# A change to a kernel

A Trainium2 kernel in Tile for eight cores. Each change is traced through the code before it is run; then its result is given, and at the end why.

## The inputs

From the reference program:

~~~python
kernel_name = 'mk_recurrent_d1_jaxref_r8_b58ba0'
_drawn_inputs = setup_float32
def setup_float32(seed: int=0):
    np.random.seed(seed)
    _w = jnp.asarray
    def _L0_attn_setup():
        import jax, jax.numpy as jnp
        import numpy as np
        EMBED_DIM = 256
        NUM_HEADS = 32
        HEAD_DIM = EMBED_DIM // NUM_HEADS
        BATCH = 2
        SEQ_LEN = 256
        key = jax.random.key(0)
        ks = jax.random.split(key, 5)
        scale = 1.0 / np.sqrt(EMBED_DIM)
        x = jax.random.normal(ks[0], (BATCH, SEQ_LEN, EMBED_DIM), dtype=jnp.float32)
        Wq = jax.random.normal(ks[1], (EMBED_DIM, EMBED_DIM), dtype=jnp.float32) * scale
        Wk = jax.random.normal(ks[2], (EMBED_DIM, EMBED_DIM), dtype=jnp.float32) * scale
        Wv = jax.random.normal(ks[3], (EMBED_DIM, EMBED_DIM), dtype=jnp.float32) * scale
        Wo = jax.random.normal(ks[4], (EMBED_DIM, EMBED_DIM), dtype=jnp.float32) * scale
        return {'x': x, 'Wq': Wq, 'Wk': Wk, 'Wv': Wv, 'Wo': Wo}
    _L0_attn_in = _L0_attn_setup()
    def _L0_ffn_setup():
        import jax, jax.numpy as jnp
        import numpy as np
        N_GROUP = 8
        TOPK_GROUP = 3
        TOP_K = 6
        ROUTED_SCALE = 1.0
        key = jax.random.key(0)
        ks = jax.random.split(key, 8)
        B, S, H, I, E = (2, 256, 256, 128, 32)
        SI = 2 * I
        s = 0.02
        return {'hidden_states': jax.random.normal(ks[0], (B, S, H), jnp.float32), 'gate_weight': jax.random.normal(ks[1], (E, H), jnp.float32) * s, 'w1': jax.random.normal(ks[2], (E, I, H), jnp.float32) * s, 'w2': jax.random.normal(ks[3], (E, H, I), jnp.float32) * s, 'w3': jax.random.normal(ks[4], (E, I, H), jnp.float32) * s, 'sw1': jax.random.normal(ks[5], (SI, H), jnp.float32) * s, 'sw2': jax.random.normal(ks[6], (H, SI), jnp.float32) * s, 'sw3': jax.random.normal(ks[7], (SI, H), jnp.float32) * s}
    _L0_ffn_in = _L0_ffn_setup()
    _d = {'L0_attn_x': _L0_attn_in['x'], 'L0_attn_Wq': _L0_attn_in['Wq'], 'L0_attn_Wk': _L0_attn_in['Wk'], 'L0_attn_Wv': _L0_attn_in['Wv'], 'L0_attn_Wo': _L0_attn_in['Wo'], 'L0_ffn_gate_weight': _L0_ffn_in['gate_weight'], 'L0_ffn_w1': _L0_ffn_in['w1'], 'L0_ffn_w2': _L0_ffn_in['w2'], 'L0_ffn_w3': _L0_ffn_in['w3'], 'L0_ffn_sw1': _L0_ffn_in['sw1'], 'L0_ffn_sw2': _L0_ffn_in['sw2'], 'L0_ffn_sw3': _L0_ffn_in['sw3']}
    _x0 = _d['L0_attn_x']
    _d['L0_attn_x'] = jax.random.normal(jax.random.fold_in(jax.random.key(0), 1), (8, 512, 256), dtype=_x0.dtype)
    del _x0
    return _d
def setup_float32(seed=0):
    import zlib
    import numpy as np
    out = dict(_drawn_inputs(seed))
    spreads = {}
    factors = {'L0_attn_Wq': 7.196,
     'L0_attn_Wk': 7.267,
     'L0_attn_Wv': 7.167,
     'L0_attn_Wo': 7.189,
     'L0_ffn_gate_weight': 8.0,
     'L0_ffn_w1': 8.0,
     'L0_ffn_w2': 8.0,
     'L0_ffn_w3': 8.0,
     'L0_ffn_sw1': 7.606,
     'L0_ffn_sw2': 7.551,
     'L0_ffn_sw3': 7.53}
    for name, (base, spread) in spreads.items():
        noise = np.random.default_rng([zlib.crc32(name.encode()), seed]).standard_normal(out[name].shape)
        drawn = base * np.exp(spread * noise) if base else spread * noise
        out[name] = jnp.asarray(drawn.astype(out[name].dtype))
    for name, factor in factors.items():
        out[name] = (out[name] * factor).astype(out[name].dtype)
    return out
def setup_inputs():
    return {k: jnp.asarray(v).astype(jnp.bfloat16) for k, v in setup_float32(0).items()}
~~~

## The kernel

This version passes the check below. Lines that stand in the diff are not repeated here, as marked.

~~~python
import numpy as np
import concourse.bass as bass
import concourse.tile as tile
from concourse import mybir
from concourse.masks import make_identity
BF = mybir.dt.bfloat16
F32 = mybir.dt.float32
F32R = mybir.dt.float32r
ALU = mybir.AluOpType
ACT = mybir.ActivationFunctionType
X = mybir.AxisListType.X
GROUPS = [list(range(8))]
ALL = ("core_a", "core_b", "hbm")
def input_shard_spec():
    return {
        "L0_attn_x": (ALL, None, None),
        "L0_ffn_w1": (ALL, None, None),
# ... lines 18 to 323 stand in the diff
~~~

## The check

Each version is built for the chip and then run in the instruction-level simulator with its race detector on. The run must end, and the outputs must be finite and agree with the reference within bounds. A version can fail by a data race, a semaphore race, a deadlock, NaN or inf, wrong values, a read of memory that it has not written, or a refusal by the build. The simulator fills memory that was never written with NaN and refuses most reads of bytes that still belong to an earlier tile. Tile gives a tile its slot at its first write; tiles of one tag take their slots in the order in which the code first writes them, while other ready work may be reordered; a deadlock over slots is found when the kernel is built.

## Change 1, to the kernel above

~~~diff
--- before.py
+++ after.py
@@ -18,306 +18,347 @@
         "L0_ffn_w2": (ALL, None, None),
         "L0_ffn_w3": (ALL, None, None),
     }
+ENG = mybir.EngineType
 def kernel(tc: tile.TileContext, ins: dict, outs: list) -> None:
     nc = tc.nc
-    out = outs[0]
+    with tc.manual_schedule(engines={ENG.PE, ENG.Activation, ENG.DVE, ENG.Pool, ENG.SP}):
+        _body(tc, nc, ins, outs[0])
+def _body(tc, nc, ins, out):
+    from contextlib import ExitStack
     x_d = ins["L0_attn_x"]
     act = nc.scalar.activation
     ISC = float(1.0 / np.sqrt(8.0))
-    from contextlib import ExitStack
+    V, P_, T = nc.vector, nc.gpsimd, nc.tensor
     with ExitStack() as st:
         sb = st.enter_context(tc.sbuf_pool(name="sb", bufs=1))
         wk = st.enter_context(tc.sbuf_pool(name="wk", bufs=3))
         dr = st.enter_context(tc.tile_pool(name="dr", bufs=1, space=bass.MemoryType.DRAM))
-        xb = sb.tile([128, 4, 256], BF, name="xb")
-        nc.sync.dma_start(out=xb[:], in_=x_d[0, :, :].rearrange("(p j) e -> p j e", j=4))
-        gw = sb.tile([32, 256], BF, name="gw")
-        nc.scalar.dma_start(out=gw[:], in_=ins["L0_ffn_gate_weight"][:, :])
-        w1n = sb.tile([128, 4, 256], BF, name="w1n")
-        w3n = sb.tile([128, 4, 256], BF, name="w3n")
-        w2n = sb.tile([128, 4, 2, 128], BF, name="w2n")
-        nc.sync.dma_start(out=w1n[:], in_=ins["L0_ffn_w1"].rearrange("e i h -> i e h"))
-        nc.scalar.dma_start(out=w3n[:], in_=ins["L0_ffn_w3"].rearrange("e i h -> i e h"))
-        nc.sync.dma_start(out=w2n[:], in_=ins["L0_ffn_w2"].rearrange("e (k p) i -> p e k i", p=128))
-        def load2(name, key, eng):
-            t = sb.tile([128, 2, 256], BF, name=name)
-            eng.dma_start(out=t[:], in_=ins[key].rearrange("(k p) f -> p k f", p=128))
-            return t
-        wq = load2("wq", "L0_attn_Wq", nc.scalar)
-        wkk = load2("wkk", "L0_attn_Wk", nc.sync)
-        wv = load2("wv", "L0_attn_Wv", nc.scalar)
-        wo = load2("wo", "L0_attn_Wo", nc.sync)
-        sw1 = load2("sw1", "L0_ffn_sw1", nc.scalar)
-        sw3 = load2("sw3", "L0_ffn_sw3", nc.sync)
-        sw2 = load2("sw2", "L0_ffn_sw2", nc.scalar)
-        ident = sb.tile([128, 128], BF, name="ident")
-        make_identity(nc, ident[:])
-        ones = sb.tile([128, 128], BF, name="ones")
-        nc.gpsimd.memset(ones[:], 1.0)
-        epst = sb.tile([128, 1], F32, name="epst")
-        nc.gpsimd.memset(epst[:], 1e-5)
-        wq32 = sb.tile([128, 2, 256], F32R, name="wq32")
-        wk32 = sb.tile([128, 2, 256], F32R, name="wk32")
-        nc.gpsimd.tensor_copy(out=wk32[:], in_=wkk[:])
-        nc.gpsimd.tensor_copy(out=wq32[:], in_=wq[:])
-        wsend = sb.tile([128, 4, 768], BF, name="wsend")
-        wall = [sb.tile([128, 8, 768], BF, name=f"wall{c}") for c in range(4)]
-        sws = sb.tile([128, 2, 2, 128], BF, name="sws")
-        sw1T = sb.tile([128, 2, 2, 128], BF, name="sw1T")
-        sw3T = sb.tile([128, 2, 2, 128], BF, name="sw3T")
-        sw2T = sb.tile([128, 2, 2, 128], BF, name="sw2T")
-        wvT = sb.tile([128, 2, 2, 128], BF, name="wvT")
-        gT = sb.tile([128, 2, 32], BF, name="gT")
-        xrT = sb.tile([128, 2, 512], BF, name="xrT")
-        xnT = sb.tile([128, 2, 512], BF, name="xnT")
-        xn = sb.tile([128, 4, 256], BF, name="xn")
-        xnr = sb.tile([128, 4, 256], F32R, name="xnr")
-        cebc = sb.tile([128, 32, 512], BF, name="cebc")
-        s_sb = sb.tile([128, 4, 256], BF, name="s_sb")
         ps_m = st.enter_context(tc.psum_pool(name="ps_m", bufs=2))
         ps_h = st.enter_context(tc.psum_pool(name="ps_h", bufs=2))
         ps_y = st.enter_context(tc.psum_pool(name="ps_y", bufs=2))
-        flip = [0]
-        def evac(o, i):
-            flip[0] ^= 1
-            if flip[0]:
-                nc.vector.tensor_copy(out=o, in_=i)
+        def S(name, shape, dt=BF):
+            return sb.tile(shape, dt, name=name)
+        gw = S("gw", [32, 256])
+        xb = S("xb", [128, 4, 256])
+        w1n = S("w1n", [128, 4, 256])
+        w3n = S("w3n", [128, 4, 256])
+        w2n = S("w2n", [128, 4, 2, 128])
+        wq, wkk, wv, wo, sw1, sw3, sw2 = [S(n, [128, 2, 256]) for n in ("wq", "wkk", "wv", "wo", "sw1", "sw3", "sw2")]
+        ident = S("ident", [128, 128])
+        zer = S("zer", [128, 256])
+        scr = S("scr", [128, 1], F32)
+        epst = S("epst", [128, 1], F32)
+        wsend = S("wsend", [128, 4, 768])
+        wall = [S(f"wall{c}", [128, 8, 768]) for c in range(4)]
+        sw1T, sw3T, sw2T, wvT = [S(n, [128, 2, 2, 128]) for n in ("sw1T", "sw3T", "sw2T", "wvT")]
+        cebc = S("cebc", [128, 32, 512])
+        s_sb = S("s_sb", [128, 4, 256])
+        pieces = [(0, 2), (2, 1), (3, 1)]
+        osb = [S(f"osb{i}", [128, n, 256]) for i, (j0, n) in enumerate(pieces)]
+        oall = [S(f"oall{i}", [128, 8, n, 256]) for i, (j0, n) in enumerate(pieces)]
+        ld = nc.sync.dma_start
+        ld(out=gw[:], in_=ins["L0_ffn_gate_weight"][:, :])
+        ld(out=xb[:], in_=x_d[0, :, :].rearrange("(p j) e -> p j e", j=4))
+        w1v = ins["L0_ffn_w1"].rearrange("e i h -> i e h")
+        w3v = ins["L0_ffn_w3"].rearrange("e i h -> i e h")
+        w2v = ins["L0_ffn_w2"].rearrange("e (k p) i -> p e k i", p=128)
+        for a, b in ((0, 1), (1, 4)):
+            ld(out=w1n[:, a:b], in_=w1v[:, a:b])
+            ld(out=w3n[:, a:b], in_=w3v[:, a:b])
+            for e in range(a, b):
+                ld(out=w2n[:, e], in_=w2v[:, e])
+        for t, key in ((wkk, "L0_attn_Wk"), (wq, "L0_attn_Wq"), (sw1, "L0_ffn_sw1"), (sw3, "L0_ffn_sw3"),
+                       (sw2, "L0_ffn_sw2"), (wv, "L0_attn_Wv"), (wo, "L0_attn_Wo")):
+            ld(out=t[:], in_=ins[key].rearrange("(k p) f -> p k f", p=128))
+        cc = st.enter_context(tc.collective(
+            replica_groups=GROUPS, shared_outs=[w[:] for w in wall] + [o[:] for o in oall], sems=7))
+        V.memset(zer[:], 0.0)
+        V.memset(scr[:], 1.0)
+        V.memset(epst[:], 1e-5)
+        act(out=scr[:], in_=scr[:], func=ACT.Ln)
+        make_identity(nc, ident[:])
+        wps = ps_m.tile([128, 256], F32, name="wps", tag="m")
+        for _ in range(10):
+            T.matmul(wps[:], zer[:, 0:128], zer[:], start=True, stop=True)
+        rr = [0]
+        def hp(shape, dt, name):
+            rr[0] += 1
+            k = rr[0] % 3
+            if k == 0:
+                return ps_m.tile(shape, dt, name=name, tag="m")
+            return ps_h.tile(shape, dt, name=name, tag=("h1", "h3")[k - 1])
+        def cp(eng, o, i):
+            if eng is nc.scalar:
+                eng.copy(out=o, in_=i)
             else:
-                nc.scalar.copy(out=o, in_=i)
-        def transposes(blocks, dst):
+                eng.tensor_copy(out=o, in_=i)
+        def transposes(blocks, dst, eng, name, alloc=None):
             n = len(blocks)
             w = blocks[0].shape[0]
-            p = ps_m.tile([128, n, w], BF, name="tp", tag="m")
+            p = (alloc or hp)([128, n, w], BF, name)
             for q, b in enumerate(blocks):
-                nc.tensor.transpose(p[:, q, :], b, ident[:w, :w])
-            evac(dst, p[:])
-        st6 = sb.tile([128, 4, 6], F32, name="st6")
-        mv = sb.tile([128, 4, 2], F32, name="mv")
-        for j in range(4):
-            nc.vector.bn_stats(out=st6[:, j, :], in_=xb[:, j, :])
-            nc.vector.bn_aggr(out=mv[:, j, :], in_=st6[:, j, :])
-        std = sb.tile([128, 4], F32, name="std")
-        act(out=std[:], in_=mv[:, :, 1], func=ACT.Sqrt, bias=epst[:])
-        rstd = sb.tile([128, 4], F32, name="rstd")
-        nc.vector.reciprocal(out=rstd[:], in_=std[:])
-        for j in range(4):
-            nc.vector.tensor_scalar(
-                out=xnr[:, j, :], in0=xb[:, j, :], scalar1=mv[:, j, 0:1], scalar2=rstd[:, j : j + 1],
-                op0=ALU.subtract, op1=ALU.mult)
-        for j in range(4):
-            nc.vector.tensor_scalar(
-                out=xn[:, j, :], in0=xb[:, j, :], scalar1=mv[:, j, 0:1], scalar2=rstd[:, j : j + 1],
-                op0=ALU.subtract, op1=ALU.mult)
-        with tc.collective(replica_groups=GROUPS, shared_outs=[w[:] for w in wall], sems=4) as cc:
-            incs = []
-            for c in range(4):
-                blocks = [w1n[:, c, k * 128 : (k + 1) * 128] for k in range(2)]
-                blocks += [w3n[:, c, k * 128 : (k + 1) * 128] for k in range(2)]
-                blocks += [w2n[:, c, k, :] for k in range(2)]
-                transposes(blocks, wsend[:, c, :].rearrange("p (q i) -> p q i", q=6))
-                incs.append(cc.remote_dma_broadcast_einops(
-                    wall[c][:], wsend[:, c, :], remote_sem=cc.sems[c], repeat="R p f -> S p R f"))
-            for c in range(4):
-                cc.wait_inc(cc.sems[c], incs[c], acquire=[wall[c][:]])
-        transposes([gw[:, 0:128], gw[:, 128:256]], gT[:])
+                T.transpose(p[:, q, :], b, ident[:w, :w])
+            cp(eng, dst, p[:])
+        def mp(shape, dt, name):
+            return ps_m.tile(shape, dt, name=name, tag="m")
+        gsm = S("gsm", [32, 1], F32)
+        V.tensor_reduce(out=gsm[:], in_=gw[:], axis=X, op=ALU.add)
+        V.tensor_scalar(out=gsm[:], in0=gsm[:], scalar1=-1.0 / 256, scalar2=None, op0=ALU.mult)
+        gc = S("gc", [32, 2, 256])
+        V.tensor_scalar(out=gc[:, 0, :], in0=gw[:], scalar1=gsm[:], scalar2=None, op0=ALU.add)
+        V.scalar_tensor_tensor(out=gc[:, 1, :], in0=gw[:], scalar=gsm[:], in1=gc[:, 0, :],
+                               op0=ALU.add, op1=ALU.subtract)
+        gT = S("gT", [128, 4, 32])
+        transposes([gc[:, v, k * 128 : (k + 1) * 128] for v in range(2) for k in range(2)], gT[:], nc.scalar, "gTp")
+        xrT = S("xrT", [128, 2, 512])
         for k in range(2):
             transposes([xb[:, j, k * 128 : (k + 1) * 128] for j in range(4)],
-                       xrT[:, k, :].rearrange("p (j t) -> p j t", j=4))
-        for k in range(2):
-            transposes([xn[:, j, k * 128 : (k + 1) * 128] for j in range(4)],
-                       xnT[:, k, :].rearrange("p (j t) -> p j t", j=4))
-        gs_ps = ps_m.tile([128, 32], F32, name="gs_ps", tag="m")
-        for k in range(2):
-            nc.tensor.matmul(gs_ps[:], ones[:], gT[:, k, :], start=(k == 0), stop=(k == 1))
-        gsum = sb.tile([128, 32], F32, name="gsum")
-        nc.vector.tensor_copy(out=gsum[:], in_=gs_ps[:])
-        lg_ps = ps_m.tile([128, 4, 32], F32, name="lg_ps", tag="m")
-        for j in range(4):
-            for k in range(2):
-                nc.tensor.matmul(lg_ps[:, j, :], xrT[:, k, j * 128 : (j + 1) * 128], gT[:, k, :],
-                                 start=(k == 0), stop=(k == 1))
-        L = sb.tile([128, 4, 32], F32, name="L")
-        for j in range(4):
-            nc.vector.scalar_tensor_tensor(
-                out=L[:, j, :], in0=gsum[:], scalar=mv[:, j, 0:1], in1=lg_ps[:, j, :],
-                op0=ALU.mult, op1=ALU.subtract)
-        nrstd = sb.tile([128, 4], F32, name="nrstd")
-        nc.vector.tensor_scalar(out=nrstd[:], in0=rstd[:], scalar1=-1.0, scalar2=None, op0=ALU.mult)
-        nc.vector.tensor_tensor(out=L[:], in0=L[:], in1=nrstd[:].unsqueeze(2).to_broadcast([128, 4, 32]), op=ALU.mult)
-        gm = sb.tile([128, 4, 8], F32, name="gm")
-        nc.vector.tensor_reduce(out=gm[:].rearrange("p j g -> p (j g)"),
-                                in_=L[:].rearrange("p j (g q) -> p (j g) q", q=4), axis=X, op=ALU.max)
-        g8 = sb.tile([128, 4, 8], F32, name="g8")
-        for j in range(4):
-            nc.vector.max(out=g8[:, j, :], in_=gm[:, j, :])
-        ind = sb.tile([128, 4, 8], F32, name="ind")
-        nc.vector.tensor_tensor(out=ind[:], in0=gm[:], in1=g8[:, :, 2:3].to_broadcast([128, 4, 8]), op=ALU.is_lt)
-        ml = sb.tile([128, 4, 32], F32, name="ml")
-        nc.vector.scalar_tensor_tensor(
+                       xrT[:, k, :].rearrange("p (j t) -> p j t", j=4), nc.scalar, f"xrp{k}")
+        st6 = S("st6", [128, 4, 6], F32)
+        mv = S("mv", [128, 4, 2], F32)
+        for j in range(4):
+            V.bn_stats(out=st6[:, j, :], in_=xb[:, j, :])
+        for j in range(4):
+            V.bn_aggr(out=mv[:, j, :], in_=st6[:, j, :])
+        rstd = S("rstd", [128, 4], F32)
+        lnv = S("lnv", [128, 4], F32)
+        act(out=lnv[:], in_=mv[:, :, 1], func=ACT.Ln, bias=epst[:])
+        act(out=rstd[:], in_=lnv[:], func=ACT.Exp, scale=-0.5)
+        nmr = S("nmr", [128, 4], F32)
+        V.scalar_tensor_tensor(out=nmr[:], in0=mv[:, :, 0], scalar=-1.0, in1=rstd[:], op0=ALU.mult, op1=ALU.mult)
+        def wblocks(c):
+            b = [w1n[:, c, k * 128 : (k + 1) * 128] for k in range(2)]
+            b += [w3n[:, c, k * 128 : (k + 1) * 128] for k in range(2)]
+            return b + [w2n[:, c, k, :] for k in range(2)]
+        winc = [None] * 4
+        def weights(c, eng, alloc=None):
+            transposes(wblocks(c), wsend[:, c, :].rearrange("p (q i) -> p q i", q=6), eng, f"wp{c}", alloc)
+            winc[c] = cc.remote_dma_broadcast_einops(
+                wall[c][:], wsend[:, c, :], remote_sem=cc.sems[c], repeat="R p f -> S p R f")
+        def wwait(c):
+            cc.wait_inc(cc.sems[c], winc[c], acquire=[wall[c][:]])
+        weights(0, nc.scalar)
+        lg_ps = hp([128, 4, 32], F32, "lg_ps")
+        for j in range(4):
+            for v in range(2):
+                for k in range(2):
+                    T.matmul(lg_ps[:, j, :], xrT[:, k, j * 128 : (j + 1) * 128], gT[:, v * 2 + k, :],
+                             start=(v == 0 and k == 0), stop=(v == 1 and k == 1))
+        xnr = S("xnr", [128, 4, 256], F32R)
+        xn = S("xn", [128, 4, 256])
+        xnT = S("xnT", [128, 2, 512])
+        for j in range(4):
+            act(out=xnr[:, j, :], in_=xb[:, j, :], func=ACT.Identity, bias=nmr[:, j : j + 1], scale=rstd[:, j : j + 1])
+        for j in range(4):
+            P_.tensor_scalar(out=xn[:, j, :], in0=xb[:, j, :], scalar1=mv[:, j, 0:1], scalar2=rstd[:, j : j + 1],
+                             op0=ALU.subtract, op1=ALU.mult)
+        wq32 = S("wq32", [128, 2, 256], F32R)
+        wk32 = S("wk32", [128, 2, 256], F32R)
+        P_.tensor_copy(out=wk32[:], in_=wkk[:])
+        P_.tensor_copy(out=wq32[:], in_=wq[:])
+        weights(1, nc.scalar)
+        L = S("L", [128, 4, 32], F32)
+        V.tensor_tensor(out=L[:], in0=lg_ps[:], in1=rstd[:].unsqueeze(2).to_broadcast([128, 4, 32]), op=ALU.mult)
+        gm = S("gm", [128, 4, 8], F32)
+        V.tensor_reduce(out=gm[:].rearrange("p j g -> p (j g)"),
+                        in_=L[:].rearrange("p j (g q) -> p (j g) q", q=4), axis=X, op=ALU.max)
+        g8 = S("g8", [128, 4, 8], F32)
+        for j in range(4):
+            V.max(out=g8[:, j, :], in_=gm[:, j, :])
+        ex = S("ex", [128, 4, 32], F32)
+        V.tensor_tensor(out=ex[:], in0=L[:], in1=g8[:, :, 0:1].to_broadcast([128, 4, 32]), op=ALU.subtract)
+        act(out=ex[:], in_=ex[:], func=ACT.Exp)
+        ind = S("ind", [128, 4, 8], F32)
+        V.tensor_tensor(out=ind[:], in0=gm[:], in1=g8[:, :, 2:3].to_broadcast([128, 4, 8]), op=ALU.is_lt)
+        ml = S("ml", [128, 4, 32], F32)
+        V.scalar_tensor_tensor(
             out=ml[:].rearrange("p j (g q) -> p (j g) q", q=4),
             in0=ind[:].rearrange("p j g -> p (j g)").unsqueeze(2).to_broadcast([128, 32, 4]),
             scalar=-1e30, in1=L[:].rearrange("p j (g q) -> p (j g) q", q=4), op0=ALU.mult, op1=ALU.add)
-        m8 = sb.tile([128, 4, 8], F32, name="m8")
-        for j in range(4):
-            nc.vector.max(out=m8[:, j, :], in_=ml[:, j, :])
-        ex = sb.tile([128, 4, 32], F32, name="ex")
-        nc.vector.tensor_tensor(out=ex[:], in0=L[:], in1=m8[:, :, 0:1].to_broadcast([128, 4, 32]), op=ALU.subtract)
-        act(out=ex[:], in_=ex[:], func=ACT.Exp)
-        sel = sb.tile([128, 4, 32], F32, name="sel")
-        nc.vector.tensor_tensor(out=sel[:], in0=ml[:], in1=m8[:, :, 5:6].to_broadcast([128, 4, 32]), op=ALU.is_ge)
-        nc.vector.tensor_tensor(out=sel[:], in0=sel[:], in1=ex[:], op=ALU.mult)
-        zz = sb.tile([128, 4], F32, name="zz")
-        ss = sb.tile([128, 4], F32, name="ss")
-        nc.vector.tensor_reduce(out=zz[:], in_=ex[:], axis=X, op=ALU.add)
-        nc.vector.tensor_reduce(out=ss[:], in_=sel[:], axis=X, op=ALU.add)
-        den = sb.tile([128, 4], F32, name="den")
-        nc.vector.scalar_tensor_tensor(out=den[:], in0=zz[:], scalar=1e-20, in1=ss[:], op0=ALU.mult, op1=ALU.add)
-        nc.vector.reciprocal(out=den[:], in_=den[:])
-        comb = sb.tile([128, 4, 32], BF, name="comb")
-        for j in range(4):
-            nc.vector.tensor_scalar(out=comb[:, j, :].rearrange("p (c r) -> p r c", r=8),
-                                    in0=sel[:, j, :].rearrange("p (r c) -> p r c", c=4),
-                                    scalar1=den[:, j : j + 1], scalar2=None, op0=ALU.mult)
-        cT_ps = ps_m.tile([32, 4, 128], BF, name="cT_ps", tag="m")
-        for j in range(4):
-            nc.tensor.transpose(cT_ps[:, j, :], comb[:, j, :], ident[:])
-        cT = sb.tile([32, 4, 128], BF, name="cT")
-        nc.vector.tensor_copy(out=cT[:], in_=cT_ps[:])
-        ce_d = dr.tile([32, 512], BF, name="ce_d")
-        nc.sync.dma_start(out=ce_d[:], in_=cT[:].rearrange("e j t -> e (j t)"))
-        for c in range(4):
-            nc.sync.dma_start(out=cebc[:, c * 8 : (c + 1) * 8, :],
-                              in_=ce_d[c * 8 : (c + 1) * 8, :].partition_broadcast(128))
-        for (src, dst) in ((sw1, sw1T), (sw3, sw3T)):
-            transposes([src[:, ib, k * 128 : (k + 1) * 128] for ib in range(2) for k in range(2)],
-                       dst[:].rearrange("p a b i -> p (a b) i"))
-        transposes([sw2[:, hk, ib * 128 : (ib + 1) * 128] for ib in range(2) for hk in range(2)],
-                   sw2T[:].rearrange("p a b i -> p (a b) i"))
-        transposes([wv[:, ek, fk * 128 : (fk + 1) * 128] for fk in range(2) for ek in range(2)],
-                   wvT[:].rearrange("p a b i -> p (a b) i"))
-        G_ps = ps_m.tile([128, 2, 256], F32, name="G_ps", tag="m")
+        m8 = S("m8", [128, 4, 8], F32)
+        for j in range(4):
+            V.max(out=m8[:, j, :], in_=ml[:, j, :])
+        sel = S("sel", [128, 4, 32], F32)
+        V.tensor_tensor(out=sel[:], in0=ml[:], in1=m8[:, :, 5:6].to_broadcast([128, 4, 32]), op=ALU.is_ge)
+        V.tensor_tensor(out=sel[:], in0=sel[:], in1=ex[:], op=ALU.mult)
+        zz = S("zz", [128, 4], F32)
+        ss = S("ss", [128, 4], F32)
+        V.tensor_reduce(out=zz[:], in_=ex[:], axis=X, op=ALU.add)
+        V.tensor_reduce(out=ss[:], in_=sel[:], axis=X, op=ALU.add)
+        den = S("den", [128, 4], F32)
+        V.scalar_tensor_tensor(out=den[:], in0=zz[:], scalar=1e-20, in1=ss[:], op0=ALU.mult, op1=ALU.add)
+        V.reciprocal(out=den[:], in_=den[:])
+        comb = S("comb", [128, 4, 32])
+        for j in range(4):
+            V.tensor_scalar(out=comb[:, j, :].rearrange("p (c r) -> p r c", r=8),
+                            in0=sel[:, j, :].rearrange("p (r c) -> p r c", c=4),
+                            scalar1=den[:, j : j + 1], scalar2=None, op0=ALU.mult)
+        for k in range(2):
+            transposes([xn[:, j, k * 128 : (k + 1) * 128] for j in range(4)],
+                       xnT[:, k, :].rearrange("p (j t) -> p j t", j=4), nc.scalar, f"xnp{k}")
+        G_ps = hp([128, 2, 256], F32, "G_ps")
         for eb in range(2):
             for j in range(4):
-                nc.tensor.matmul(G_ps[:, eb, :], xnr[:, j, eb * 128 : (eb + 1) * 128], xnr[:, j, :],
-                                 start=(j == 0), stop=(j == 3))
-        G = sb.tile([128, 2, 256], F32R, name="G")
-        evac(G[:], G_ps[:])
-        M_ps = ps_m.tile([128, 2, 256], F32, name="M_ps", tag="m")
+                T.matmul(G_ps[:, eb, :], xnr[:, j, eb * 128 : (eb + 1) * 128], xnr[:, j, :],
+                         start=(j == 0), stop=(j == 3))
+        G = S("G", [128, 2, 256], F32R)
+        cp(nc.scalar, G[:], G_ps[:])
+        for src, dst, nm in ((sw1, sw1T, "s1p"), (sw3, sw3T, "s3p")):
+            transposes([src[:, ib, k * 128 : (k + 1) * 128] for ib in range(2) for k in range(2)],
+                       dst[:].rearrange("p a b i -> p (a b) i"), nc.scalar, nm)
+        M_ps = hp([128, 2, 256], F32, "M_ps")
         for eb in range(2):
             for k in range(2):
-                nc.tensor.matmul(M_ps[:, eb, :], G[:, k, eb * 128 : (eb + 1) * 128], wk32[:, k, :],
-                                 start=(k == 0), stop=(k == 1))
-        M = sb.tile([128, 2, 256], F32R, name="M")
-        evac(M[:], M_ps[:])
+                T.matmul(M_ps[:, eb, :], G[:, k, eb * 128 : (eb + 1) * 128], wk32[:, k, :],
+                         start=(k == 0), stop=(k == 1))
+        M = S("M", [128, 2, 256], F32R)
+        cp(nc.scalar, M[:], M_ps[:])
+        transposes([sw2[:, hk, ib * 128 : (ib + 1) * 128] for ib in range(2) for hk in range(2)],
+                   sw2T[:].rearrange("p a b i -> p (a b) i"), nc.scalar, "s2p")
         S_ps = ps_m.tile([128, 2, 256], F32, name="S_ps", tag="m")
         for eb in range(2):
             for k in range(2):
-                nc.tensor.matmul(S_ps[:, eb, :], wq32[:, k, eb * 128 : (eb + 1) * 128], M[:, k, :],
-                                 start=(k == 0), stop=(k == 1))
-        smax = sb.tile([128, 2], F32, name="smax")
-        nc.vector.tensor_reduce(out=smax[:], in_=S_ps[:], axis=X, op=ALU.max)
-        nc.vector.tensor_scalar(out=smax[:], in0=smax[:], scalar1=-ISC, scalar2=None, op0=ALU.mult)
-        A = sb.tile([128, 2, 256], BF, name="A")
-        zrow = sb.tile([128, 2], F32, name="zrow")
+                T.matmul(S_ps[:, eb, :], wq32[:, k, eb * 128 : (eb + 1) * 128], M[:, k, :],
+                         start=(k == 0), stop=(k == 1))
+        cT_ps = ps_m.tile([32, 4, 128], BF, name="cT_ps", tag="m")
+        for j in range(4):
+            T.transpose(cT_ps[:, j, :], comb[:, j, :], ident[:])
+        cT = S("cT", [32, 4, 128])
+        V.tensor_copy(out=cT[:], in_=cT_ps[:])
+        ce_d = dr.tile([32, 512], BF, name="ce_d")
+        ld(out=ce_d[:], in_=cT[:].rearrange("e j t -> e (j t)"))
+        for a, lo, hi in [(0, 8, 16), (0, 16, 24), (0, 24, 32), (1, 0, 16), (1, 16, 32)]:
+            ld(out=cebc[:, lo:hi, a * 256 : a * 256 + 256],
+               in_=ce_d[lo:hi, a * 256 : a * 256 + 256].partition_broadcast(128))
+        smax = S("smax", [128, 2], F32)
+        V.tensor_reduce(out=smax[:], in_=S_ps[:], axis=X, op=ALU.max)
+        V.tensor_scalar(out=smax[:], in0=smax[:], scalar1=-ISC, scalar2=None, op0=ALU.mult)
+        A = S("A", [128, 2, 256])
+        zrow = S("zrow", [128, 2], F32)
         for eb in range(2):
             act(out=A[:, eb, :], in_=S_ps[:, eb, :], func=ACT.Exp, bias=smax[:, eb : eb + 1], scale=ISC,
                 accum_out=zrow[:, eb : eb + 1])
-        nc.vector.reciprocal(out=zrow[:], in_=zrow[:])
-        wos = sb.tile([128, 2, 256], BF, name="wos")
-        for eb in range(2):
-            nc.vector.tensor_scalar(out=wos[:, eb, :], in0=wo[:, eb, :], scalar1=zrow[:, eb : eb + 1],
-                                    scalar2=None, op0=ALU.mult)
-        P_ps = ps_m.tile([128, 2, 256], F32, name="P_ps", tag="m")
-        for fb in range(2):
-            for k in range(2):
-                nc.tensor.matmul(P_ps[:, fb, :], A[:, k, fb * 128 : (fb + 1) * 128], wos[:, k, :],
-                                 start=(k == 0), stop=(k == 1))
-        P = sb.tile([128, 2, 256], BF, name="P")
-        evac(P[:], P_ps[:])
-        R_ps = ps_m.tile([128, 2, 256], F32, name="R_ps", tag="m")
-        for eb in range(2):
-            for k in range(2):
-                nc.tensor.matmul(R_ps[:, eb, :], wvT[:, k, eb, :], P[:, k, :], start=(k == 0), stop=(k == 1))
-        Rt = sb.tile([128, 2, 256], BF, name="Rt")
-        evac(Rt[:], R_ps[:])
-        for jp in range(2):
-            s_ps = ps_m.tile([128, 2, 256], F32, name="s_ps", tag="m")
+        def cebc_pe(n, eng):
+            cps = ps_m.tile([128, 2, 256], F32, name="cps", tag="m")
+            for q in range(2):
+                for j in range(2):
+                    T.matmul(cps[:, q, j * 128 : (j + 1) * 128],
+                             comb[:, j, n + q : n + q + 1].to_broadcast([128, 128]), ident[:], start=True, stop=True)
+            cp(eng, cebc[:, n : n + 2, 0:256], cps[:])
+        def units(piece, step):
+            if step == 0:
+                return [([sw1T[:, q, k, :] for k in range(2)], [sw3T[:, q, k, :] for k in range(2)],
+                         sw2T[:, q, :, :].rearrange("p a i -> p (a i)")) for q in range(2)], None
+            per = 2 if pieces[piece][1] == 2 else 4
+            n0 = (step - 1) * per
+            r = []
+            for n in range(n0, n0 + per):
+                w = wall[n // 8][:, n % 8, :]
+                r.append(([w[:, k * 128 : (k + 1) * 128] for k in range(2)],
+                          [w[:, 256 + k * 128 : 256 + (k + 1) * 128] for k in range(2)], w[:, 512:768]))
+            return r, n0
+        def front(piece, step):
+            j0, nt = pieces[piece]
+            t0, nk = j0 * 128, nt * 128
+            us, n0 = units(piece, step)
+            nu = len(us)
+            h1 = ps_h.tile([128, nu, nk], F32, name="h1", tag="h1")
+            h3 = ps_h.tile([128, nu, nk], F32, name="h3", tag="h3")
+            for q, (a, b, _) in enumerate(us):
+                for k in range(2):
+                    T.matmul(h1[:, q, :], a[k], xnT[:, k, t0 : t0 + nk], start=(k == 0), stop=(k == 1))
+            for q, (a, b, _) in enumerate(us):
+                for k in range(2):
+                    T.matmul(h3[:, q, :], b[k], xnT[:, k, t0 : t0 + nk], start=(k == 0), stop=(k == 1))
+            g = wk.tile([128, nu, nk], BF, name="g", tag="g")
+            act(out=g[:], in_=h1[:], func=ACT.Silu)
+            h = wk.tile([128, nu, nk], BF, name="h", tag="h")
+            if n0 is None:
+                V.tensor_tensor(out=h[:], in0=h3[:], in1=g[:], op=ALU.mult)
+            else:
+                u = wk.tile([128, nu, nk], BF, name="u", tag="u")
+                V.tensor_tensor(out=u[:], in0=h3[:], in1=cebc[:, n0 : n0 + nu, t0 : t0 + nk], op=ALU.mult)
+                V.tensor_tensor(out=h[:], in0=u[:], in1=g[:], op=ALU.mult)
+            return h
+        ys = [None] * 3
+        last = [16, 8, 8]
+        oinc = [None] * 3
+        def back(piece, step, h):
+            us, _ = units(piece, step)
+            nt = pieces[piece][1]
+            if step == 0:
+                ys[piece] = ps_y.tile([128, nt, 256], F32, name="y", tag="y")
+            for q in range(len(us)):
+                for jj in range(nt):
+                    T.matmul(ys[piece][:, jj, :], h[:, q, jj * 128 : (jj + 1) * 128], us[q][2],
+                             start=(step == 0 and q == 0 and jj == 0),
+                             stop=(step == last[piece] and q == len(us) - 1), skip_group_check=True)
+            if step == last[piece]:
+                finish(piece)
+        def finish(piece):
+            j0, nt = pieces[piece]
+            gl = wk.tile([128, nt, 256], BF, name="gl", tag="gl")
+            act(out=gl[:], in_=ys[piece][:], func=ACT.Silu)
+            z = wk.tile([128, nt, 256], BF, name="z", tag="z")
+            V.tensor_tensor(out=z[:], in0=gl[:], in1=s_sb[:, j0 : j0 + nt, :], op=ALU.mult)
+            V.tensor_tensor(out=osb[piece][:], in0=z[:], in1=xb[:, j0 : j0 + nt, :], op=ALU.add)
+            oinc[piece] = cc.remote_dma_broadcast_einops(
+                oall[piece][:], osb[piece][:], remote_sem=cc.sems[4 + piece], repeat="R p a f -> S p R a f")
+        wos = S("wos", [128, 2, 256])
+        P = S("P", [128, 2, 256])
+        Rt = S("Rt", [128, 2, 256])
+        def e_wos():
+            V.reciprocal(out=zrow[:], in_=zrow[:])
+            for eb in range(2):
+                V.tensor_scalar(out=wos[:, eb, :], in0=wo[:, eb, :], scalar1=zrow[:, eb : eb + 1],
+                                scalar2=None, op0=ALU.mult)
+        def e_wv():
+            transposes([wv[:, ek, fk * 128 : (fk + 1) * 128] for fk in range(2) for ek in range(2)],
+                       wvT[:].rearrange("p a b i -> p (a b) i"), nc.scalar, "wvp", mp)
+        def e_P():
+            P_ps = mp([128, 2, 256], F32, "P_ps")
+            for fb in range(2):
+                for k in range(2):
+                    T.matmul(P_ps[:, fb, :], A[:, k, fb * 128 : (fb + 1) * 128], wos[:, k, :],
+                             start=(k == 0), stop=(k == 1))
+            cp(nc.scalar, P[:], P_ps[:])
+        def e_R():
+            R_ps = mp([128, 2, 256], F32, "R_ps")
+            for eb in range(2):
+                for k in range(2):
+                    T.matmul(R_ps[:, eb, :], wvT[:, k, eb, :], P[:, k, :], start=(k == 0), stop=(k == 1))
+            cp(nc.scalar, Rt[:], R_ps[:])
+        def e_s(jp):
+            s_ps = mp([128, 2, 256], F32, "s_ps")
             for jj in range(2):
                 for k in range(2):
                     j = jp * 2 + jj
-                    nc.tensor.matmul(s_ps[:, jj, :], xnT[:, k, j * 128 : (j + 1) * 128], Rt[:, k, :],
-                                     start=(k == 0), stop=(k == 1))
-            evac(s_sb[:, jp * 2 : jp * 2 + 2, :], s_ps[:])
-        osb = [sb.tile([128, 2, 256], BF, name=f"osb{h}") for h in range(2)]
-        oall = [sb.tile([128, 8, 2, 256], BF, name=f"oall{h}") for h in range(2)]
-        def w13(step, q):
-            if step == 0:
-                return [sw1T[:, q, k, :] for k in range(2)], [sw3T[:, q, k, :] for k in range(2)]
-            n = (step - 1) * 2 + q
-            w = wall[n // 8]
-            r = n % 8
-            return ([w[:, r, k * 128 : (k + 1) * 128] for k in range(2)],
-                    [w[:, r, 256 + k * 128 : 256 + (k + 1) * 128] for k in range(2)])
-        def w2(step, q):
-            if step == 0:
-                return sw2T[:, q, :, :].rearrange("p a i -> p (a i)")
-            n = (step - 1) * 2 + q
-            return wall[n // 8][:, n % 8, 512:768]
-        def front(half, step):
-            t0 = half * 256
-            h1 = ps_h.tile([128, 2, 256], F32, name="h1", tag="h1")
-            h3 = ps_h.tile([128, 2, 256], F32, name="h3", tag="h3")
-            for q in range(2):
-                a, b = w13(step, q)
-                for k in range(2):
-                    nc.tensor.matmul(h1[:, q, :], a[k], xnT[:, k, t0 : t0 + 256], start=(k == 0), stop=(k == 1))
-                for k in range(2):
-                    nc.tensor.matmul(h3[:, q, :], b[k], xnT[:, k, t0 : t0 + 256], start=(k == 0), stop=(k == 1))
-            g = wk.tile([128, 2, 256], BF, name="g", tag="g")
-            act(out=g[:], in_=h1[:], func=ACT.Silu)
-            h = wk.tile([128, 2, 256], BF, name="h", tag="h")
-            if step == 0:
-                nc.vector.tensor_tensor(out=h[:], in0=h3[:], in1=g[:], op=ALU.mult)
-            else:
-                n = (step - 1) * 2
-                u = wk.tile([128, 2, 256], BF, name="u", tag="u")
-                nc.vector.tensor_tensor(out=u[:], in0=h3[:], in1=cebc[:, n : n + 2, t0 : t0 + 256], op=ALU.mult)
-                nc.vector.tensor_tensor(out=h[:], in0=u[:], in1=g[:], op=ALU.mult)
-            return h
-        def back(half, step, h, y):
-            for q in range(2):
-                for jj in range(2):
-                    nc.tensor.matmul(y[:, jj, :], h[:, q, jj * 128 : (jj + 1) * 128], w2(step, q),
-                                     start=(step == 0 and q == 0 and jj == 0), stop=(step == 16 and q == 1),
-                                     skip_group_check=True)
-        with tc.collective(replica_groups=GROUPS, shared_outs=[o[:] for o in oall], sems=2) as cc:
-            pend = None
-            ys = [None, None]
-            def finish(half):
-                y = ys[half]
-                gl = wk.tile([128, 2, 256], BF, name="gl", tag="gl")
-                act(out=gl[:], in_=y[:], func=ACT.Silu)
-                z = wk.tile([128, 2, 256], BF, name="z", tag="z")
-                nc.vector.tensor_tensor(out=z[:], in0=gl[:], in1=s_sb[:, half * 2 : half * 2 + 2, :], op=ALU.mult)
-                nc.vector.tensor_tensor(out=osb[half][:], in0=z[:], in1=xb[:, half * 2 : half * 2 + 2, :], op=ALU.add)
-                inc = cc.remote_dma_broadcast_einops(
-                    oall[half][:], osb[half][:], remote_sem=cc.sems[half], repeat="R p a f -> S p R a f")
-                return inc
-            incs = [None, None]
-            for half in range(2):
-                for step in range(17):
-                    if step == 0:
-                        ys[half] = ps_y.tile([128, 2, 256], F32, name="y", tag="y")
-                    h = front(half, step)
-                    if pend is not None:
-                        back(*pend)
-                        if pend[1] == 16:
-                            incs[pend[0]] = finish(pend[0])
-                    pend = (half, step, h, ys[half])
-            back(*pend)
-            incs[1] = finish(1)
-            for half in range(2):
-                cc.wait_inc(cc.sems[half], incs[half], acquire=[oall[half][:]])
+                    T.matmul(s_ps[:, jj, :], xnT[:, k, j * 128 : (j + 1) * 128], Rt[:, k, :],
+                             start=(k == 0), stop=(k == 1))
+            cp(nc.scalar, s_sb[:, jp * 2 : jp * 2 + 2, :], s_ps[:])
+        cebc_pe(0, nc.scalar)
+        hooks = {
+            (0, 0): [lambda: cebc_pe(2, nc.scalar), lambda: wwait(0)],
+            (0, 1): [lambda: cebc_pe(4, nc.scalar), lambda: weights(2, nc.scalar, mp), lambda: wwait(1)],
+            (0, 2): [lambda: cebc_pe(6, nc.scalar), e_wos, lambda: weights(3, nc.scalar, mp),
+                     lambda: wwait(2), lambda: wwait(3)],
+            (0, 3): [e_wv],
+            (0, 4): [e_P],
+            (0, 6): [e_R],
+            (0, 8): [lambda: e_s(0)],
+            (0, 10): [lambda: e_s(1)],
+        }
+        pend = None
+        for piece in range(3):
+            for step in range(last[piece] + 1):
+                h = front(piece, step)
+                if pend is not None:
+                    back(*pend)
+                pend = (piece, step, h)
+                for f in hooks.get((piece, step), []):
+                    f()
+        back(*pend)
         ov = out.rearrange("r (p j) e -> p r j e", j=4)
-        for half in range(2):
-            nc.sync.dma_start(out=ov[:, :, half * 2 : half * 2 + 2, :], in_=oall[half][:])
+        for i, (j0, nt) in enumerate(pieces):
+            cc.wait_inc(cc.sems[4 + i], oinc[i], acquire=[oall[i][:]])
+            ld(out=ov[:, :, j0 : j0 + nt, :], in_=oall[i][:])
~~~

### Trace

1. Hunk listing (one hunk, in order).
 - The body moves into `_body` under `tc.manual_schedule`, with five engines named.
 - All loads go to `nc.sync`, and the weight loads are split `(0, 1), (1, 4)`.
 - A single `tc.collective` with `sems=7` is entered early over `wall` and `oall`.
 - `zer`, `scr` and `wps` are new warm-up tiles.
 - `hp` rotates head tiles over tags m, h1 and h3.
 - The gate is centred through `gsm`, `gc` and a four-slice `gT`; `rstd` comes from Ln and Exp; `xnr` moves to the scalar engine and `xn` to Pool.
 - `cebc` is filled partly by matmul (`cebc_pe`) and partly by DMA.
 - Halves become `pieces = [(0, 2), (2, 1), (3, 1)]`, and late head work runs from `hooks`.

2. Names and order of definition. `_body` is resolved when `kernel` is called. `P_` (Pool) and `P` (tile) differ, as do `S` (helper) and `S_ps`. `winc[c]` is set in `weights(c)` before `wwait(c)` reads it, for c = 0..3. `oinc[i]` is set in `finish(i)`, which `back` calls at `last` = 16, 8, 8.

3. PSUM space. Tag m has 2 slots, h1 and h3 have 2 each, y has 2: 2+4+2 = 8 banks. Widest tiles: `h1` [128,2,256] or [128,4,128] F32 = 2048 B; `wp` [128,6,128] BF = 1536 B; `lg_ps` 512 B. Each fits one bank. In SBUF, `wall` 48 KiB, `cebc` 32, `oall` 16, `wk` about 15 and the rest around 40 stay far below 208 KiB.

4. Could program order with shared slots lock up? The `hp` order is gTp h1, xrp0 h3, xrp1 m, wp0 h1, lg h3, wp1 m, xnp0 h1, xnp1 h3, G m, s1p h1, s3p h3, M m, s2p h1. Then `S_ps`, `cT_ps` and `cps` take m.
 - `s3p` needs lg released by DVE's `L`; `L` needs only lg and `rstd`, both earlier.
 - `cT_ps` needs M released, which a scalar copy does before it. Its transposes need `comb`, which stands ahead of the `cT` copy on DVE.
 - The first `cps` needs `cT_ps` released by DVE's `cT` copy, or `S_ps` released by two Exp calls. These need `smax`, which DVE computes after the `cT` copy; that copy needs PE work issued before `cps`.
 - On the scalar engine, `ex` Exp waits for DVE's `ex`, which needs lg; PE produced lg from `gT` and `xrT`, copied earlier.
 No edge points to later work on any queue.

5. Main loop slots. `front(0,0)` takes h1 and h3 after s1p and s3p are copied. `front(0,1)` runs, then `back(0,0)` makes y. The `h` tile lives for one extra front, and `wk` has 3. At the end, `back(0,16)` with `finish(0)` comes after `front(1,0)`; the third y at `back(2,0)` needs only y of piece 0 released, done by that `finish`'s Silu. The slots move forward.

6. Waits across cores: can one core wait for a send that stands behind a wait? Sends 0 and 1 precede the loop. Hook (0,0) waits 0; hook (0,1) sends 2, waits 1; hook (0,2) sends 3, waits 2 and 3. Every wait c has send c before it, on all eight cores in the same order, so even one queue carrying both cannot close a cycle. Semaphores 0..3 and 4..6 each serve one broadcast, so no other increment meets a wait. The engine that carries `wait_inc` is not printed.

7. Is each `wall` slice acquired before use? In piece 0, `n0 = (step - 1) * 2`: step 1 reads n 0,1 in wall0; step 5 reads n 8,9 in wall1; step 9 wall2; step 16 reads n 30,31 in wall3. `wwait(0)` is before step 1, and the others by step 2. In pieces 1 and 2, step 8 gives n 28..31. All reads stand behind `acquire=[wall[c][:]]`.

8. Coverage of `cebc`. By matmul: n 0..7, columns 0:256, from `cebc_pe(0)`, (2), (4), (6). By DMA: `(0, 8, 16), (0, 16, 24), (0, 24, 32)` for columns 0:256, `(1, 0, 16), (1, 16, 32)` for 256:512. This is all of 32x512, with no overlap. Pair (2) is written in hook (0,0), read at step 2; pair (4) in hook (0,1), read at step 3; pair (6) in hook (0,2), read at step 4. No hole is found.

9. Value from `cebc_pe`. With stationary `comb[:, j, n+q]` broadcast over 128 columns and moving `ident`, out[m,t] = sum over p of comb[p]*ident[p,t] = comb[t,j,n+q]: the weight of token t on every partition. The stationary step 0 lies in the range -1,023 to 1,024 that the Trainium skill's TensorE page gives for fast weight load. Four groups share a bank, each complete after one matmul, so a later start clears bits but leaves data, as the PSUM page says.

10. Accumulation in y. `start` holds only for step 0, q 0, jj 0. With nt = 2 the jj = 1 columns find cleared bits and overwrite, then accumulate. With nt = 1 the tile has its own bank. For h1 and h3, each q group finishes k = 0,1 before the next starts.

11. Does the centred gate equal the old logits? Old: (mean*sum(gw) - lg) * -rstd. New: rstd * x·(gw - sum(gw)/256), the same algebra. `gc[:, 0]` is rounded to bf16, and `gc[:, 1]` carries (gw + gsm) - gc0; `gT` index v*2+k matches the block order, v outer. The residual leaves about 2^-17 relative error, too small to move routing except at near-exact ties. Using `g8[:, :, 0:1]` for `ex` is sound: the top group maximum is the overall maximum, and that group is always selected.

12. Normalisation. Exp(-0.5*Ln(var+eps)) is 1/sqrt. `nmr` = -mean*rstd, and Identity gives x*rstd + nmr into F32R. `xn` on Pool reads only SBUF, with `mv` and `rstd` as [128,1] scalars. `scr` is set to 1 before Ln, giving 0; nobody reads it later. `zer` is memset before the warm-up matmuls; `wps` has no reader.

13. Late head work. `e_wos` at (0,2) reads `zrow`, written by both Exp calls; `e_wv` (0,3), `e_P` (0,4), `e_R` (0,6), `e_s` (0,8) and (0,10) each follow their source. `finish(0)` reads `s_sb` after (0,10). `s_sb` rows 2 and 3 come from `e_s(1)`, ahead of pieces 1 and 2.

14. DMA and operands. `ce_d` is written then read through a tracked DRAM tile, so the semaphore wait that the DMA page demands can be placed. `w2n[:, e]` [128,2,128] matches `w2v[:, e]`. PSUM appears as one input in each DVE operation, and Pool takes none. `ov[:, :, j0 : j0 + nt, :]` has shape [128,8,nt,256], equal to `oall[i]`, and covers j 0..3. The broadcast with a size-1 axis for pieces 1 and 2 fits the pattern `R p a f`; its builder is not printed.

15. Weighing. No fault was followed to a failure. The riskiest access is the step-1 read of `cebc` and `wall[0]`: `cebc_pe(0, nc.scalar)` before the loop and `lambda: wwait(0)` in hook (0,0) close it. Remaining doubt lies in the unseen handling of collectives under manual order and of the size-1 axis. The forecast is that it will pass.

Verdict before the run: it passes the check (chance of passing: 82 in 100).

### Result

The version passed the check.

## Why change 1 passed

A near version was refused by the build:

~~~text
AssertionError: tensor_scalar on nc.gpsimd: op0=add and op1=pow must each be one of bypass, add, subtract, mult, max, min, is_equal, is_gt, is_ge, is_le, is_lt, the Pool engine's TENSOR_SCALAR op set (neuron-cc: NCC_IXCG966 "Instruction engine check failed (Pool)"; a bit-vector op pair is a Vector-engine-only form there, NCC_IBIR766). not_equal and the bit-vector ops run on nc.vector.tensor_scalar; divide, pow, mod and abs_max on neither engine's tensor_scalar
~~~

From that version to this one:

~~~diff
--- before.py
+++ after.py
@@ -48,4 +48,5 @@
         zer = S("zer", [128, 256])
         scr = S("scr", [128, 1], F32)
+        epst = S("epst", [128, 1], F32)
         wsend = S("wsend", [128, 4, 768])
         wall = [S(f"wall{c}", [128, 8, 768]) for c in range(4)]
@@ -73,6 +74,7 @@
             replica_groups=GROUPS, shared_outs=[w[:] for w in wall] + [o[:] for o in oall], sems=7))
         V.memset(zer[:], 0.0)
-        V.memset(scr[:], 0.0)
-        act(out=scr[:], in_=scr[:], func=ACT.Exp)
+        V.memset(scr[:], 1.0)
+        V.memset(epst[:], 1e-5)
+        act(out=scr[:], in_=scr[:], func=ACT.Ln)
         make_identity(nc, ident[:])
         wps = ps_m.tile([128, 256], F32, name="wps", tag="m")
@@ -120,5 +122,7 @@
             V.bn_aggr(out=mv[:, j, :], in_=st6[:, j, :])
         rstd = S("rstd", [128, 4], F32)
-        P_.tensor_scalar(out=rstd[:], in0=mv[:, :, 1], scalar1=1e-5, scalar2=-0.5, op0=ALU.add, op1=ALU.pow)
+        lnv = S("lnv", [128, 4], F32)
+        act(out=lnv[:], in_=mv[:, :, 1], func=ACT.Ln, bias=epst[:])
+        act(out=rstd[:], in_=lnv[:], func=ACT.Exp, scale=-0.5)
         nmr = S("nmr", [128, 4], F32)
         V.scalar_tensor_tensor(out=nmr[:], in0=mv[:, :, 0], scalar=-1.0, in1=rstd[:], op0=ALU.mult, op1=ALU.mult)
~~~

The spot that broke nearby is the normalisation. The near version computed `rstd` on Pool with `op0=ALU.add, op1=ALU.pow`. Its message states the deciding rule: each op of a Pool `tensor_scalar` must belong to a printed set, and `pow` works on neither engine's `tensor_scalar`. The passing version uses `act(out=lnv[:], in_=mv[:, :, 1], func=ACT.Ln, bias=epst[:])`, then Exp with `scale=-0.5`. That gives (var + 1e-5)^-0.5, with `epst` written by `V.memset(epst[:], 1e-5)`. The Pool `tensor_scalar` left, for `xn`, uses `ALU.subtract` and `ALU.mult`, both listed.

Elsewhere, the gathered weights are the riskiest reads. By default `cc.wait_inc` holds no engine; it makes this core's later reads and writes of the `acquire=` buffer wait for the count. So `wwait(0)` in hook (0, 0) must be traced before step 1 reads `wall[0]`, and `wwait(1)` to `wwait(3)` before steps 5, 9 and 13; they are. The four `cebc_pe` calls and five DMAs together fill all of `cebc`, each pair before its step. The run shows no race, but nothing about the chip.

The trace in hindsight. The forecast was right. Steps 7 and 8 decided the main data reads; step 12 verified the algebra of `rstd` but never tested the `xn` ops against Pool's set, which is the rule the near version met.

Step 3 is false in "the rest around 40": the other SBUF tiles come to about 57 KiB, for a total near 168 KiB, still under 208. Step 6 treats `wait_inc` as an instruction that some engine carries ("The engine that carries `wait_inc` is not printed"): by default no engine does; it binds the later accesses to the acquired buffers. No cycle was possible through it. Step 14's "PSUM appears as one input in each DVE operation" holds only as at most one: many DVE operations here, such as `bn_stats`, read no PSUM.

Steps 6 and 14 rested on unprinted builder behaviour; the pass settles, for the simulator, manual scheduling with one seven-semaphore collective and the size-1 axis.

To carry over. When an elementwise operation is moved between engines, check each ALU op against that engine's permitted set as well as the formula; here `pow` on Pool was refused while Ln followed by Exp on the scalar engine passed.
